# A change to a kernel

A Trainium2 kernel in raw Bass. Each change is traced through the code before it is run; then its result is given, and at the end why.

## The inputs

The reference program's inputs, by name, type and shape:

~~~text
x: float32 [8, 56, 256]
ctx_1024: float32 [8, 1500, 128]
mask_BxS2_bf1: bool [8, 1500]
L0_xattn_Wq: float32 [256, 2048]
L0_xattn_Wk: float32 [128, 2048]
L0_xattn_Wv: float32 [128, 2048]
L0_xattn_Wo: float32 [2048, 256]
L0_xattn_gq: float32 [128]
L0_xattn_gk: float32 [128]
L0_ffn_w_fc: float32 [1024, 256]
L0_ffn_w_proj: float32 [256, 1024]
L1_xattn_Wq: float32 [256, 2048]
L1_xattn_Wk: float32 [128, 1024]
L1_xattn_Wv: float32 [128, 1024]
L1_xattn_Wo: float32 [2048, 256]
L1_ffn_gate_w: float32 [8, 256]
L1_ffn_w_gate: float32 [8, 256, 176]
L1_ffn_w_up: float32 [8, 256, 176]
L1_ffn_w_down: float32 [8, 176, 256]
L1_ffn_sw_gate: float32 [256, 352]
L1_ffn_sw_up: float32 [256, 352]
L1_ffn_sw_down: float32 [352, 256]
~~~

## The kernel

This version passes the check below. Parts that the changes do not touch are left out, as marked.

~~~python
import math
from contextlib import ExitStack
import concourse.bass as bass
from concourse import mybir
ALU = mybir.AluOpType
ACT = mybir.ActivationFunctionType
AX = mybir.AxisListType
F32 = mybir.dt.float32
F16 = mybir.dt.float16
U8 = mybir.dt.uint8
B, SQ, DM = 8, 56, 256
SK, CD = 1500, 128
H, HD = 16, 128
KV1 = 8
KP, KT = 125, 12
NT, TP = 4, 112
TOK = NT * TP
KK = DM // 128
HU = 8
QU = HU * SQ
QJ = QU // TP
NU = B * H // HU
SW = KT * QU
FF = 4 * DM
FO = FF // 128
E, EI = 8, 176
IT = 88
NHT = E * EI // IT
NST = 2 * EI // IT
EXPG = 3
NC = KT // EXPG
CH = EXPG * QU
NSC = 2
SHIFT = 11 * math.log(2.0)
NEG = -1.0e30
def wait(eng, sem, value):
    if isinstance(value, int) and value <= 0:
        return
    eng.wait_ge(sem, value)
def build(nc, x, ctx, mask, Wq0, Wk0, Wv0, Wo0, gq, gk, w_fc, w_proj,
          Wq1, Wk1, Wv1, Wo1, gate_w, w_gate, w_up, w_down, sw_gate, sw_up, sw_down, out):
    with ExitStack() as st:
        def sb(name, shape, dt=F32):
            return st.enter_context(nc.sbuf_tensor(name, shape, dt))
        def ps(name, shape, dt=F32):
            return st.enter_context(nc.psum_tensor(name, shape, dt))
        def sem(name):
            return st.enter_context(nc.semaphore(name))
        ctx_flat = sb("ctx16", [128, B * 2 * KT * CD], F16)[:, :]
        ctx16 = ctx_flat.rearrange("p (b l t c) -> p b l t c", b=B, l=2, t=KT)
        ctxT_flat = sb("ctxT", [128, 2 * B * KT * KP], F16)[:, :]
        ctxT = ctxT_flat.rearrange("p (l b t n) -> p l b t n", l=2, b=B, t=KT)
        S_flat = sb("S", [128, 2 * SW])[:, :]
        S = S_flat.rearrange("p (r n) -> p r n", r=2)
        qk_flat = sb("qk", [128, B * 2 * 2 * QU], F16)[:, :]
        qk = qk_flat.rearrange("p (g b l n) -> p b g l n", b=B, g=2, l=2)
# ... lines 57 to 71 left out
        rden = xn_flat[:, QU:2 * QU]
# ... lines 73 to 79 left out
        shift = sb("shift", [128, 1])
# ... lines 81 to 97 left out
        p_hi = [wbuf[0:KP, SW:SW + CH // 2].bitcast(F16).rearrange("p (t n) -> p t n", t=EXPG),
                xnT[0:KP, :, :].rearrange("p k n -> p (k n)")[:, 0:CH // 2].bitcast(F16)
                .rearrange("p (t n) -> p t n", t=EXPG)]
        def chunk(slot, c):
            return slots[slot][0:KP, c * CH:(c + 1) * CH].rearrange("p (t n) -> p t n", t=EXPG)
        def p_lo(slot, c):
            return slots[slot][0:KP, c * CH:c * CH + CH // 2].bitcast(F16).rearrange("p (t n) -> p t n", t=EXPG)
        def tiles(slot):
            return slots[slot][0:KP].rearrange("p (t n) -> p t n", t=KT)
        def slot_of(l, u):
            return (0, 2)[u % 2] if l == 0 else u % 3
        wq_sb = S0[:, 0:KK * H * HD].rearrange("p (k n) -> p k n", k=KK)
# ... lines 110 to 155 left out
            .rearrange("p (n d) -> p n d", d=DM)
        hT = S_flat[0:IT, 0:(NHT + NST) * TOK] \
            .rearrange("p (n t) -> p n t", t=TOK)
        pk = ps("pk", [128, 2, 1024])
        praw = ps("praw", [128, 2, 512])
        pA = ps("pA", [128, 512])
        pB = ps("pB", [128, 512])
        pA16 = pA[:, :].bitcast(F16)
        pB16 = pB[:, :].bitcast(F16)
        bank = [pk[:, 0, 0:512], pk[:, 0, 512:1024], pk[:, 1, 0:512], pk[:, 1, 512:1024]]
        PV0, DEN0 = pB[:, 0:QU], pA[:, 0:QU]
        def banks1(g):
            return bank[g][:, 0:QU], bank[2 + g][:, 0:QU]
        def fold_bank(l, n):
            return (praw[:, n % 2, :] if l == 0 or n % 4 < 2 else (pA, pB)[n % 2][:, :])[:, 0:TOK]
        ld_x, ld_g, ld_wk, ld_wq, ld_mask = sem("ld_x"), sem("ld_g"), sem("ld_wk"), sem("ld_wq"), sem("ld_mask")
        ld_ctx = [sem(f"ld_ctx{b}") for b in range(B)]
        ld_wvo = [sem(f"ld_wvo{l}") for l in range(2)]
        ld_wo_hi = [sem(f"ld_wo_hi{l}") for l in range(2)]
        ld_ffn, ld_wq1, ld_wk1, ld_moe, ld_wd = sem("ld_ffn"), sem("ld_wq1"), sem("ld_wk1"), sem("ld_moe"), sem("ld_wd")
        idz, consts, chain, pchain = sem("idz"), sem("consts"), sem("chain"), sem("pchain")
        ln_var, ln_rstd, xn_ready, xnT_ps, xnT_ready = (sem("ln_var"), sem("ln_rstd"), sem("xn_ready"),
                                                        sem("xnT_ps"), sem("xnT_ready"))
        ctxT_ps, ctxT_hi, ctxT_lo = sem("ctxT_ps"), sem("ctxT_hi"), sem("ctxT_lo")
        ctx_hi, ctx_lo = sem("ctx_hi"), sem("ctx_lo")
# ... lines 181 to 209 left out
        at = [Attn(0), Attn(1)]
# ... lines 211 to 222 left out
        def _(sp):
# ... lines 224 to 233 left out
            for b in range(2, B):
                wait(sp, ctxT_ps, 3 * (b - 1))
                wait(sp, ctx_lo, b - 1)
                sp.dma_start(stage[0:KP, b % 2], cv[:, b]).then_inc(ld_ctx[b], 16)
            wait(sp, k_ps, NU * KT)
            wait(sp, k_red, NU * KT)
            sp.dma_start(wv_sb, Wv0.rearrange("c (h d) -> c h d", h=H)).then_inc(ld_wvo[0], 16)
            wo0_v = Wo0.rearrange("(h d) n -> d h n", h=H)
            sp.dma_start(wo_lo, wo0_v[:, 0:HU, :]).then_inc(ld_wvo[0], 16)
            wait(sp, at[0].pv, NC * (NU - 1))
            sp.dma_start(wo_hi[0], wo0_v[:, HU:H, :]).then_inc(ld_wo_hi[0], 16)
            wait(sp, at[0].pv, NC * NU)
            sp.dma_start(wfc_sb, w_fc.rearrange("(o p) d -> p o d", p=128)).then_inc(ld_ffn, 16)
            sp.dma_start(wpj_sb, w_proj.rearrange("(o p) d -> p o d", p=128)).then_inc(ld_ffn, 16)
# ... lines 248 to 250 left out
            sp.dma_start(wq_sb, Wq1.rearrange("(k p) n -> p k n", p=128)).then_inc(ld_wq1, 16)
            wait(sp, at[1].pv, NC * (NU - 2))
            sp.dma_start(wv_sb[:, 0:KV1, :], Wv1.rearrange("c (h d) -> c h d", h=KV1)).then_inc(ld_wvo[1], 16)
            wo1_v = Wo1.rearrange("(h d) n -> d h n", h=H)
            sp.dma_start(wo_lo, wo1_v[:, 0:HU, :]).then_inc(ld_wvo[1], 16)
            wait(sp, at[1].pv, NC * (NU - 1))
            sp.dma_start(wo_hi[1], wo1_v[:, HU:H, :]).then_inc(ld_wo_hi[1], 16)
            wait(sp, at[1].raw, NU * KT)
            for e in range(E):
                sp.dma_start(wg_sb[:, e], w_gate[e].rearrange("(k p) i -> p k i", p=128)).then_inc(ld_moe, 16)
# ... lines 261 to 263 left out
            sp.dma_start(gw_sb, gate_w).then_inc(ld_moe, 16)
            wait(sp, at[1].pv, NC * NU)
            sp.dma_start(wd_sb[:, 0:NHT, :], w_down.rearrange("e (a p) d -> p (e a) d", p=IT)).then_inc(ld_wd, 16)
            sp.dma_start(wd_sb[:, NHT:NHT + NST, :], sw_down.rearrange("(a p) d -> p a d", p=IT)).then_inc(ld_wd, 16)
# ... lines 268 to 272 left out
        def _(pool):
# ... lines 274 to 281 left out
            pool.memset(ones16[:, :], 1.0).then_inc(consts, 1)
            pool.memset(shift[:, :], SHIFT).then_inc(consts, 1)
            pool.memset(half_bias[:, B:B + 3, :], 0.0).then_inc(consts, 1)
            pool.wait_ge(consts, 7)
            def ln_pow(n):
                pool.wait_ge(ln_var, n + 1)
                pool.tensor_tensor(lnr[:, :], lnv[:, :], mhalf[0:TP, :].broadcast_to([TP, NT]), ALU.pow).then_inc(ln_rstd, 1)
# ... lines 289 to 295 left out
            def subtract0(u, slot, c):
                pool.tensor_tensor(chunk(slot, c), chunk(slot, c),
                                   msp[:, :].unsqueeze(1).broadcast_to([KP, EXPG, QU]),
                                   ALU.subtract).then_inc(at[0].sub, 1)
            def sum_weights(l, u, slot, c, first):
                a, s = at[l], chunk(slot, c)
                pool.wait_ge(a.exp, NC * u + c + 1)
                steps = (NSC * EXPG - 1) * u
                for t in range(EXPG):
# ... lines 305 to 307 left out
                    if i == 1:
                        if not first:
                            pool.wait_ge(a.pv, NC * u - (0 if l == 0 else NC - 1 - NSC))
                    else:
                        pool.wait_ge(a.dsum, steps + i - 1)
                    pool.tensor_tensor(dacc, s[:, 0, :] if i == 1 else dacc, s[:, t, :], ALU.add).then_inc(a.dsum, 1)
            def low_halves(l, u, slot, c):
                a = at[l]
                pool.wait_ge(a.hi, NC * u + c + 1)
                if c < NSC:
                    pool.wait_ge(a.dsum, (NSC * EXPG - 1) * u + c * EXPG + EXPG - 1)
                pool.tensor_tensor(p_lo(slot, c), chunk(slot, c), p_hi[c % 2], ALU.subtract).then_inc(a.lo, 1)
            def unit0(u, slot, first):
                pool.wait_ge(at[0].msp, u + 1)
                subtract0(u, slot, 0)
                for c in range(NC):
                    if c + 1 < NC:
                        subtract0(u, slot, c + 1)
                    if c < NSC:
                        sum_weights(0, u, slot, c, first)
                    low_halves(0, u, slot, c)
            for g in range(2):
                unit0(g, slot_of(0, g), g == 0)
            with pool.Fori(1, B) as b:
                for g in range(2):
                    unit0(2 * b + g, slot_of(0, g), False)
            pool.wait_ge(at[0].pv, NC * NU)
            pool.wait_ge(mask_ready, 2)
            def mask_context(b):
                for l in range(2):
                    pool.tensor_tensor(ctx16[0:KP, b, l], ctx16[0:KP, b, l],
                                       mask_f[:, b, :].unsqueeze(2).broadcast_to([KP, KT, CD]),
                                       ALU.mult).then_inc(ctx_masked, 1)
# ... lines 341 to 346 left out
            def mask_bias(b, mb):
                pool.tensor_tensor(mbias[:, mb, :], half_bias[:, b, :], half_bias[:, b, :],
                                   ALU.add).then_inc(mbias_ready, 1)
            def unit1(b, g, mb, slot, first=False):
                u = 2 * b + g
                for c in range(NC):
                    if c < NSC:
                        sum_weights(1, u, slot, c, first)
                    low_halves(1, u, slot, c)
                if g == 1:
                    pool.wait_ge(at[1].score, KT * (u + 1))
                    mask_bias(b + 3, mb)
            for b in range(3):
# ... lines 360 to 362 left out
            with pool.Fori(0, 2) as i:
                for k in range(6):
                    unit1(3 * i + 2 + k // 2, k % 2, (2 + k // 2) % 3, slot_of(1, 4 + k))
            pool.wait_ge(at[1].raw, NU * KT)
            pool.memset(tri, 1.0).then_inc(pchain, 1)
            pool.wait_ge(pchain, 1)
# ... lines 369 to 372 left out
        def _(pe):
            def transpose(out_, in_, idn):
                k = in_.shape[0]
                return pe.transpose(out_, in_, idn[0:k, 0:k])
            def stream_T(n, ready, count):
                wait(pe, ready, count)
                for k in range(KK):
                    for j in range(NT):
                        mm = transpose(bank[2 + k][:, j * TP:(j + 1) * TP], xn[:, j, k * 128:(k + 1) * 128], ident)
                    mm.then_inc(xnT_ps, 1)
# ... lines 383 to 390 left out
            def context_T(b):
                pe.wait_ge(ld_ctx[b], 16)
                for q in range(3):
                    n = 3 * b + q
                    wait(pe, ctxT_lo, n - 1)
                    for i in range(4):
                        mm = transpose(praw[:, n % 2, i * KP:(i + 1) * KP], stage[0:KP, b % 2, 4 * q + i, :], ident)
                    mm.then_inc(ctxT_ps, 1)
            stream_T(0, xn_ready, NT)
            def fold(l, g):
                for i in range(HU):
                    n = l * H + g * HU + i
                    wait(pe, qk_lo, n - (1 if l == 0 else 3))
                    h = g * HU + i
                    w = wkT[0][:, h, :] if l == 0 else wkT[1][:, h // 2, :]
                    if l == 0 and i == 0:
                        pe.wait_ge(ctxT_lo, 12 + 12 * g)
                    pe.matmul(fold_bank(l, n), w, qT[l][:, i, :], start=True, stop=True).then_inc(qk_ps, 1)
            def queries(i):
                g, j = i // NT, i % NT
                wait(pe, qn_ready, i - 1)
                for n in range(2):
                    for k in range(KK):
                        mm = pe.matmul(pk[0:TP, i % 2, n * 512:(n + 1) * 512], xnT[:, k, j * TP:(j + 1) * TP],
                                       wq_sb[:, k, g * 1024 + n * 512:g * 1024 + (n + 1) * 512],
                                       start=(k == 0), stop=(k == KK - 1))
                mm.then_inc(q_ps, 1)
# ... lines 418 to 421 left out
            for i in range(2 * NT):
# ... lines 423 to 428 left out
                for n in range(2):
                    m = 2 * i + n
                    wait(pe, qT_ready, m - 1)
                    pt = pA if n == 0 else pB
                    for r in range(4):
                        hh = 4 * n + r
                        mm = transpose(pt[:, r * TP:(r + 1) * TP], qn[:, hh * 128:(hh + 1) * 128], ident)
                    mm.then_inc(qT_ps, 1)
                if i == NT - 1:
                    pe.wait_ge(qT_ready, 2 * NT)
                    fold(0, 0)
            def keys(b, g, before=None):
                u = 2 * b + g
                for t in range(KT):
                    if before:
                        before(t)
                    wait(pe, k_sq, u * KT + t - 1)
                    for n in range(2):
                        o = pk[0:KP, t % 2, n * 512:(n + 1) * 512]
                        c0 = g * 1024 + n * 512
                        for i, (lc, lw) in enumerate(((0, 0), (0, 1), (1, 0))):
                            mm = pe.matmul(o, ctxT[:, lc, b, t, :], wk16[:, lw, c0:c0 + 512],
                                           start=(i == 0), stop=(i == 2))
                    mm.then_inc(k_ps, 1)
            def scores(l, b, g, before=None):
                a, u = at[l], 2 * b + g
                for t in range(KT):
                    if before:
                        before(t)
                    wait(pe, a.score, u * KT + t - 1)
                    for i, (lc, lq) in enumerate(((0, 0), (0, 1), (1, 0))):
                        mm = pe.matmul(praw[0:KP, t % 2, 0:QU], ctxT[:, lc, b, t, :], qk[:, b, g, lq, :],
                                       start=(i == 0), stop=(i == 2))
                    mm.then_inc(a.raw, 1)
            def max_T(l, u):
                a = at[l]
                pe.wait_ge(a.mstep, (KT - 1) * (u + 1))
                for j in range(QJ):
                    mm = transpose(pA[0:TP, j * KP:(j + 1) * KP], macc[:, j * TP:(j + 1) * TP], ident)
                mm.then_inc(a.maccT, 1)
            def max_spread(l, u):
                a = at[l]
                pe.wait_ge(a.mcol, u + 1)
                for j in range(QJ):
                    mm = pe.transpose((pA, pB)[l][0:KP, j * TP:(j + 1) * TP], mcol[:, j:j + 1].broadcast_to([TP, KP]),
                                      ident[0:TP, 0:TP])
                mm.then_inc(a.mbc, 1)
            def weights(l, slot, c, den, stop):
                for t in range(EXPG):
                    pe.matmul(den, ones16[0:KP, :], p_hi[c % 2][:, t, :], start=False, stop=False)
                    mm = pe.matmul(den, ones16[0:KP, :], p_lo(slot, c)[:, t, :], start=False,
                                   stop=stop and t == EXPG - 1)
                return mm
            def attend(l, b, g, slot, c, pv, den, last=False):
                a, u = at[l], 2 * b + g
                if c == 0:
                    wait(pe, a.ac, u - l)
                pe.wait_ge(a.hi, NC * u + c + 1)
                for t in range(EXPG):
                    for lc in range(2):
                        pe.matmul(pv, ctx16[0:KP, b, lc, EXPG * c + t, :], p_hi[c % 2][:, t, :],
                                  start=(c == 0 and t == 0 and lc == 0), stop=False)
                pe.wait_ge(a.lo, NC * u + c + 1)
                for t in range(EXPG):
                    mm = pe.matmul(pv, ctx16[0:KP, b, 0, EXPG * c + t, :], p_lo(slot, c)[:, t, :],
                                   start=False, stop=(c == NC - 1 and t == EXPG - 1))
                if c == (NC - 1 if l == 0 else NSC):
                    if l == 0:
                        wait(pe, a.msp, (NU if last else u + 2))
                    pe.wait_ge(a.dsum, (NSC * EXPG - 1) * (u + 1))
                    pe.matmul(den, ones[0:KP, :], dacc, start=True, stop=False)
                if l == 1 and c >= NSC:
                    mm = weights(l, slot, c, den, c == NC - 1)
                if l == 0 and c == NC - 1:
                    for d in range(NSC, NC):
                        mm = weights(l, slot, d, den, d == NC - 1)
                mm.then_inc(a.pv, 1)
            pe.wait_ge(wk_lo, 1)
            pe.wait_ge(qn_ready, 2 * NT)
            keys(0, 0)
            pe.wait_ge(qT_ready, 4 * NT)
            fold(0, 1)
            pe.wait_ge(qk_lo, H)
            pe.wait_ge(ctx_lo, B)
            def step0(b, g, n):
                u = 2 * b + g
                bp, gp = (b, 0) if g == 1 else (b - 1, 1)
                def in_scores(t):
                    if t == 3 and n != 0:
                        max_spread(0, u - 1)
                    if t == 7 and n not in (0, 1):
                        attend(0, b - 1, g, slot_of(0, g), NC - 1, PV0, DEN0)
                def in_keys(t):
                    if t in (4, 9) and n != 0:
                        attend(0, bp, gp, slot_of(0, gp), t // 5, PV0, DEN0)
                scores(0, b, g, in_scores)
                if n != -1:
                    bn, gn = (b, 1) if g == 0 else (b + 1, 0)
                    keys(bn, gn, in_keys)
                else:
                    in_keys(4)
                    in_keys(9)
                if n != 0:
                    attend(0, bp, gp, slot_of(0, gp), 2, PV0, DEN0)
                    if n != 1:
                        pe.wait_ge(at[0].rden, u - 1)
                max_T(0, u)
            for g in range(2):
                step0(0, g, g)
            with pe.Fori(1, B - 1) as b:
                nc.disable_value_cache = True
                for g in range(2):
                    step0(b, g, None)
                nc.disable_value_cache = False
            step0(B - 1, 0, None)
            step0(B - 1, 1, -1)
            max_spread(0, NU - 1)
            attend(0, B - 1, 0, slot_of(0, 0), NC - 1, PV0, DEN0)
            for c in range(NC):
                if c == NC - 1:
                    pe.wait_ge(at[0].rden, NU - 1)
                attend(0, B - 1, 1, slot_of(0, 1), c, PV0, DEN0, last=True)
            def project(l):
                a = at[l]
                pe.wait_ge(a.ac, NU)
                pe.wait_ge(ld_wvo[l], 32)
                for h in range(H + 1):
                    if h < H:
                        wait(pe, a.oT, h - 1)
                        g, i = h // HU, h % HU
                        w = wv_sb[:, h, :] if l == 0 else wv_sb[:, h // 2, :]
                        pe.matmul(praw[:, h % 2, 0:TOK].rearrange("p (b q) -> p b q", b=B), w,
                                  acT[:, :, g, i * SQ:(i + 1) * SQ],
                                  start=True, stop=True).then_inc(a.oT_ps, 1)
                    if h > 0:
                        pe.wait_ge(a.oT, h)
                        if h == HU + 1:
                            pe.wait_ge(ld_wo_hi[l], 16)
                        w = wo_lo[:, h - 1, :] if h <= HU else wo_hi[l][:, h - 1 - HU, :]
                        for j in range(NT):
                            mm = pe.matmul(bank[j][0:TP, 0:DM], oT[l][:, (h - 1) % 2, j * TP:(j + 1) * TP],
                                           w, start=(h == 1), stop=(h == H))
                        if h == H:
                            mm.then_inc(a.y, 1)
                    if l == 0 and h == HU:
                        pe.wait_ge(wabs, 2)
                        pe.matmul(pA[:, 0:2], ones[:, :], wsum[:, :], start=True, stop=True).then_inc(wsum_ps, 1)
            project(0)
            pe.wait_ge(gam_ready, 1)
# ... lines 578 to 628 left out
            for g in range(2):
                for i in range(HU):
                    m = g * HU + i
                    wait(pe, qT_ready, 16 + m - 1)
                    for k in range(KK):
                        mm = pe.matmul(bank[m % 2][:, 0:TOK], wq_sb[:, k, m * 128:(m + 1) * 128], xnT[:, k, :],
                                       start=(k == 0), stop=(k == KK - 1))
                    mm.then_inc(qT_ps, 1)
# ... lines 637 to 639 left out
            def step1(b, g, slot, n):
                u = 2 * b + g
                def in_scores(t):
                    if t == 2 and n >= 1:
                        max_T(1, u - 1)
                    if t == 5 and n >= 1:
                        if n >= 2:
                            pe.wait_ge(at[1].sub, NC * (u - 1))
                        max_spread(1, u - 1)
                    if t > 0 and t % EXPG == 0 and n >= 2:
                        attend(1, b - 1, g, (slot + 1) % 3, t // EXPG - 1, *banks1(g))
                scores(1, b, g, in_scores)
                if n >= 2:
                    attend(1, b - 1, g, (slot + 1) % 3, NC - 1, *banks1(g))
            for u in range(4):
                step1(u // 2, u % 2, slot_of(1, u), u)
            with pe.Fori(0, 2) as i:
                nc.disable_value_cache = True
                for k in range(6):
                    step1(3 * i + 2 + k // 2, k % 2, slot_of(1, 4 + k), 9)
                nc.disable_value_cache = False
            max_T(1, NU - 1)
            for c in range(NC):
                attend(1, B - 1, 0, slot_of(1, NU - 2), c, *banks1(0))
                if c == 0:
                    pe.wait_ge(at[1].sub, NC * (NU - 1))
                    max_spread(1, NU - 1)
            for c in range(NC):
                attend(1, B - 1, 1, slot_of(1, NU - 1), c, *banks1(1))
            project(1)
            pe.wait_ge(ld_moe, 16 * (2 * E + 3))
            for k in range(KK):
                mm = transpose(pA[:, k * E:(k + 1) * E], gw_sb[:, k * 128:(k + 1) * 128], ident)
# ... lines 673 to 706 left out
        def _(act):
            act.wait_ge(ld_wk, 16)
            act.activation(wk16[:, 0, :], wk_sb, ACT.Copy, scale=16.0).then_inc(wk_hi, 1)
            def context_hi(b):
                for q in range(3):
                    n = 3 * b + q
                    act.wait_ge(ctxT_ps, n + 1)
                    act.activation(ctxT[:, 0, b, 4 * q:4 * q + 4, :].rearrange("p t n -> p (t n)"),
                                   praw[:, n % 2, 0:4 * KP], ACT.Copy).then_inc(ctxT_hi, 1)
            def stream_copy(n):
                for k in range(KK):
                    act.wait_ge(xnT_ps, KK * n + k + 1)
                    act.activation(xnT[:, k, :], bank[2 + k][:, 0:TOK], ACT.Copy).then_inc(xnT_ready, 1)
            stream_copy(0)
            def fold_hi(l, g):
                for i in range(HU):
                    n = l * H + g * HU + i
                    act.wait_ge(qk_ps, n + 1)
                    act.activation(qk[:, :, g, 0, i * SQ:(i + 1) * SQ],
                                   fold_bank(l, n).rearrange("p (b q) -> p b q", b=B),
                                   ACT.Copy).then_inc(qk_hi, 1)
            for g in range(2):
                for j in range(NT):
# ... lines 730 to 735 left out
                    for n in range(2):
                        m = 2 * i + n
                        act.wait_ge(qT_ps, m + 1)
                        if g == 1 and j == 0 and n == 0:
                            act.wait_ge(qk_ps, HU)
                        pt = pA if n == 0 else pB
                        act.activation(qT[0][:, 4 * n:4 * n + 4, j * TP:(j + 1) * TP],
                                       pt[:, 0:4 * TP].rearrange("p (h t) -> p h t", h=4),
                                       ACT.Copy).then_inc(qT_ready, 1)
                if g == 0:
                    fold_hi(0, 0)
            def square(u, t):
                act.wait_ge(k_ps, u * KT + t + 1)
                wait(act, k_red, u * KT + t - 1)
                act.activation(sq[0:KP, t % 2, :], pk[0:KP, t % 2, :], ACT.Square).then_inc(k_sq, 1)
            def exps(l, u, slot, c, first=False):
                a = at[l]
                act.wait_ge(a.sub, u * NC + c + 1)
                act.activation(chunk(slot, c), chunk(slot, c), ACT.Exp, bias=shift[0:KP, :]).then_inc(a.exp, 1)
                if not first or c > 1:
                    act.wait_ge(a.pv, NC * u + (max(0, c - 1) if l == 0 else c - 1))
                act.wait_ge(a.exp, u * NC + c + 1)
                act.activation(p_hi[c % 2], chunk(slot, c), ACT.Copy).then_inc(a.hi, 1)
            def copy_max(u):
                act.wait_ge(at[0].mbc, u + 1)
                act.activation(msp[:, :], pA[0:KP, 0:QU], ACT.Copy).then_inc(at[0].msp, 1)
            def key_r0(u):
                act.wait_ge(k_var, u + 1)
                act.activation(ktmp[:, :, :], ssq[:, :, :], ACT.Ln).then_inc(k_ln, 1)
                act.wait_ge(k_ln, u + 1)
                act.activation(krstd[:, :, :], ktmp[:, :, :], ACT.Exp, scale=-0.5).then_inc(k_r0, 1)
            act.wait_ge(wkT_ps, 4)
            act.wait_ge(wk_lo, 1)
            for t in range(KT):
                square(0, t)
            key_r0(0)
            act.wait_ge(ctx_lo, B)
            fold_hi(0, 1)
            def step0(b, g, n):
                u = 2 * b + g
                def exps0(c):
                    if n != 0:
                        exps(0, u - 1, slot_of(0, 1 - g), c, n == 1)
                if n != 0:
                    copy_max(u - 1)
                exps0(0)
                for t in range(KT):
                    if n != -1:
                        square(u + 1, t)
                    if t in (1, 6, 10):
                        exps0((1, 6, 10).index(t) + 1)
                if n != -1:
                    key_r0(u + 1)
            for g in range(2):
                step0(0, g, g)
            with act.Fori(1, B - 1) as b:
                for g in range(2):
                    step0(b, g, None)
            step0(B - 1, 0, None)
            step0(B - 1, 1, -1)
            copy_max(NU - 1)
            for c in range(NC):
                exps(0, NU - 1, slot_of(0, 1), c)
            def project(l):
                a = at[l]
                for h in range(H):
                    act.wait_ge(a.oT_ps, h + 1)
                    act.activation(oT[l][:, h % 2, :], praw[:, h % 2, 0:TOK], ACT.Copy).then_inc(a.oT, 1)
                    if l == 0 and h in (3, 5):
                        i = (h - 3) // 2
                        act.wait_ge(ld_ffn, 32)
                        wait(act, wabs, i)
                        act.activation(wabs_out, (wfc_sb, wpj_sb)[i].rearrange("p o d -> p (o d)"), ACT.Abs,
                                       accum_out=wsum[:, i:i + 1]).then_inc(wabs, 1)
            project(0)
            for k in range(KK):
                act.wait_ge(xnT_ps, KK + k + 1)
                act.activation(zT[:, 0, k, :], bank[2 + k][:, 0:TOK], ACT.Copy).then_inc(zT_hi, 1)
            act.wait_ge(gam_ready, 1)
            for j in range(NT):
                act.wait_ge(h_ps, j + 1)
                act.activation(hbuf[:, j, :], pk[0:TP, j % 2, :], ACT.Gelu, scale=gam[0:TP, 0:1]).then_inc(h_act, 1)
            for o in range(FO):
                act.wait_ge(hT_ps, o + 1)
                act.activation(hT16[:, 0, o, :], praw[:, o % 2, 0:TOK], ACT.Copy).then_inc(hT_hi, 1)
            for k in range(KK):
                act.wait_ge(xnT_ps, 2 * KK + k + 1)
                act.activation(xnT[:, k, :], bank[2 + k][:, 0:TOK], ACT.Copy).then_inc(xnT_ready, 1)
            for g in range(2):
                for i in range(HU):
                    m = g * HU + i
                    act.wait_ge(qT_ps, 16 + m + 1)
                    if g == 1 and i == 0:
                        act.wait_ge(qk_ps, H + HU)
                    act.activation(qT[1][:, i, :], bank[m % 2][:, 0:TOK], ACT.Copy).then_inc(qT_ready, 1)
                fold_hi(1, g)
            def step1(b, g, mb, slot, n):
                a, u = at[1], 2 * b + g
                if g == 0:
                    act.wait_ge(mbias_ready, b + 1)
                for t in range(KT):
                    if n >= 3 and t % EXPG == 0:
                        act.wait_ge(a.pv, NC * (u - 3) + t // EXPG + 1)
                    act.wait_ge(a.raw, u * KT + t + 1)
                    act.activation(tiles(slot)[:, t, :], praw[0:KP, t % 2, 0:QU], ACT.Identity,
                                   bias=mbias[:, mb, t:t + 1], scale=float(HD) ** -0.5).then_inc(a.score, 1)
                    if t % EXPG == EXPG - 1:
                        c = t // EXPG
                        if c < NC - 1 and n >= 2:
                            exps(1, u - 2, (slot + 1) % 3, c + 1, n == 2)
                        if c == NC - 1 and n >= 1:
                            exps(1, u - 1, (slot + 2) % 3, 0, n == 1)
            for u in range(4):
                step1(u // 2, u % 2, u // 2, slot_of(1, u), u)
            with act.Fori(0, 2) as i:
                for k in range(6):
                    step1(3 * i + 2 + k // 2, k % 2, (2 + k // 2) % 3, slot_of(1, 4 + k), 9)
            for c in range(1, NC):
                exps(1, NU - 2, slot_of(1, NU - 2), c)
            for c in range(NC):
                exps(1, NU - 1, slot_of(1, NU - 1), c)
            project(1)
            for k in range(KK):
                act.wait_ge(xnT_ps, 3 * KK + k + 1)
                act.activation(xnT[:, k, :], bank[2 + k][:, 0:TOK], ACT.Copy).then_inc(xnT_ready, 1)
            act.wait_ge(lg_sub, 1)
            act.activation(ex, lg, ACT.Exp).then_inc(lg_exp, 1)
            for n in range(NHT + NST):
                act.wait_ge(gu_ps, n + 1)
                wait(act, moeh, n - 1)
                act.activation(sil[:, n % 2, :], bank[2 * (n % 2)][0:IT, 0:TOK], ACT.Silu).then_inc(silu, 1)
        @block.vector
        def _(dve):
            links = [0]
            def link(ins):
                links[0] += 1
                ins.then_inc(chain, 1)
                dve.wait_ge(chain, links[0])
# ... lines 874 to 901 left out
            def context_lo(b):
                for q in range(3):
                    n = 3 * b + q
                    dve.wait_ge(ctxT_hi, n + 1)
                    dve.tensor_tensor(ctxT[:, 1, b, 4 * q:4 * q + 4, :].rearrange("p t n -> p (t n)"),
                                      praw[:, n % 2, 0:4 * KP],
                                      ctxT[:, 0, b, 4 * q:4 * q + 4, :].rearrange("p t n -> p (t n)"),
                                      ALU.subtract).then_inc(ctxT_lo, 1)
            def fold_lo(l, g):
                for i in range(HU):
                    n = l * H + g * HU + i
                    dve.wait_ge(qk_hi, n + 1)
                    dve.tensor_tensor(qk[:, :, g, 1, i * SQ:(i + 1) * SQ],
                                      fold_bank(l, n).rearrange("p (b q) -> p b q", b=B),
                                      qk[:, :, g, 0, i * SQ:(i + 1) * SQ], ALU.subtract).then_inc(qk_lo, 1)
            for g in range(2):
                for j in range(NT):
# ... lines 919 to 934 left out
            dve.tensor_scalar(half_bias[:, 0:B, :], mask_f[:, :, :], -NEG / 2, NEG / 2, ALU.mult,
                              ALU.add).then_inc(mask_ready, 1)
            def key_sum(u, t):
                dve.wait_ge(k_sq, u * KT + t + 1)
                dve.tensor_reduce(ssq[:, t, :], sq[0:KP, t % 2, :].rearrange("p (h d) -> p h d", h=HU),
                                  AX.X, ALU.add).then_inc(k_red, 1)
            def key_var(u):
                dve.wait_ge(k_red, KT * (u + 1))
                dve.tensor_scalar(ssq[:, :, :], ssq[:, :, :], 1.0 / 256.0, HD * 1e-5, ALU.mult,
                                  ALU.add).then_inc(k_var, 1)
            def max_step(l, u, slot, t):
                a = at[l]
                s = tiles(slot)
                dve.wait_ge(a.score, u * KT + t + 1)
                if t > 1:
                    dve.wait_ge(a.mstep, u * (KT - 1) + t - 1)
                else:
                    wait(dve, a.maccT, u)
                dve.tensor_tensor(macc[:, :], s[:, 0, :] if t == 1 else macc[:, :], s[:, t, :],
                                  ALU.max).then_inc(a.mstep, 1)
            def max_col(l, u):
                a = at[l]
                dve.wait_ge(a.maccT, u + 1)
                dve.tensor_reduce(mcol[:, :], pA[0:TP, 0:QJ * KP].rearrange("p (j s) -> p j s", j=QJ), AX.X,
                                  ALU.max).then_inc(a.mcol, 1)
            def subtract(l, u, slot, c):
                a = at[l]
                if c == 0:
                    dve.wait_ge(a.mbc, u + 1)
                s = chunk(slot, c)
                dve.tensor_tensor(s, s, pB[0:KP, 0:QU].unsqueeze(1).broadcast_to([KP, EXPG, QU]),
                                  ALU.subtract).then_inc(a.sub, 1)
            def finish(l, b, g, pv, den):
                a, u = at[l], 2 * b + g
                dve.wait_ge(a.pv, NC * (u + 1))
                if isinstance(u, int):
                    wait(dve, a.ac, u)
                dve.reciprocal(rden, den).then_inc(a.rden, 1)
                dve.wait_ge(a.rden, u + 1)
                dve.tensor_tensor(acT[:, b, g, :], pv, rden, ALU.mult).then_inc(a.ac, 1)
            def key_newton(u):
                r0, t, v = krstd[:, :, :], ktmp[:, :, :], ssq[:, :, :]
                dve.wait_ge(k_r0, u + 1)
                dve.scalar_tensor_tensor(out=t, in0=r0, scalar=-0.5, in1=r0, op0=ALU.mult,
                                         op1=ALU.mult).then_inc(k_newton, 1)
                dve.wait_ge(k_newton, 2 * u + 1)
                dve.tensor_tensor(t, t, v, ALU.mult).then_inc(k_newton, 1)
                dve.wait_ge(k_newton, 2 * u + 2)
                dve.scalar_tensor_tensor(out=r0, in0=t, scalar=1.5, in1=r0, op0=ALU.add,
                                         op1=ALU.mult).then_inc(k_rstd, 1)
            for t in range(KT):
                key_sum(0, t)
            key_var(0)
            fold_lo(0, 1)
            key_newton(0)
            def step0(b, g, n):
                a, u = at[0], 2 * b + g
                s = tiles(slot_of(0, g)).rearrange("p t (h q) -> p t h q", h=HU)
                dve.wait_ge(k_rstd, u + 1)
                if n == 0:
                    dve.wait_ge(qT_ps, 4 * NT)
                    dve.wait_ge(qk_ps, H)
                for t in range(KT):
                    if n not in (0, 1) and t % EXPG == 0 and t // EXPG < NC - 1:
                        dve.wait_ge(a.pv, NC * (u - 2) + (t // EXPG + 1 if t // EXPG < NSC else NC))
                    dve.wait_ge(a.raw, u * KT + t + 1)
                    dve.tensor_tensor(s[:, t, :, :], praw[0:KP, t % 2, 0:QU].rearrange("p (h q) -> p h q", h=HU),
                                      krstd[:, t, :].unsqueeze(2).broadcast_to([KP, HU, SQ]),
                                      ALU.mult).then_inc(a.score, 1)
                if n not in (0, 1):
                    finish(0, b - 1, g, PV0, DEN0)
                m = 1
                if n != -1:
                    for t in range(KT):
                        key_sum(u + 1, t)
                        if t in (3, 6, 9):
                            max_step(0, u, slot_of(0, g), m)
                            m += 1
                    key_var(u + 1)
                for t in range(m, KT):
                    max_step(0, u, slot_of(0, g), t)
                if n != -1:
                    key_newton(u + 1)
                max_col(0, u)
            for g in range(2):
                step0(0, g, g)
            with dve.Fori(1, B - 1) as b:
                for g in range(2):
                    step0(b, g, None)
            step0(B - 1, 0, None)
            step0(B - 1, 1, -1)
            for g in range(2):
                finish(0, B - 1, g, PV0, DEN0)
            def residual(l):
                dve.wait_ge(at[l].y, 1)
                for j in range(NT):
                    dve.tensor_tensor(x_sb[:, j, :], bank[j][0:TP, 0:DM], x_sb[:, j, :],
                                      ALU.add).then_inc(at[l].x, 1)
                dve.wait_ge(at[l].x, NT)
            dve.wait_ge(wsum_ps, 1)
            inv = 1.0 / float(FF * DM)
            dve.tensor_scalar(gam[:, :], pA[:, 0:2], inv, None, ALU.mult).then_inc(gam_ready, 1)
            dve.wait_ge(gam_ready, 1)
            dve.tensor_scalar(thr[:, 0, :], gam[:, :], 1e-6, 0.5, ALU.add, ALU.mult)
# ... lines 1039 to 1046 left out
            for q in range(8):
                dve.wait_ge(ternT_ps, q + 1)
                pt = (pA16 if q % 2 == 0 else pB16)[:, 0:512]
                if q < 4:
                    dve.tensor_copy(fcT[:, q // 2, 512 * (q % 2):512 * (q % 2) + 512], pt).then_inc(ternT, 1)
# ... lines 1052 to 1054 left out
            def clip_absmax(src, j, ready):
                dve.tensor_scalar(src[:, j, :], src[:, j, :], amx[:, j:j + 1], namx[:, j:j + 1],
                                  ALU.min, ALU.max).then_inc(ready, 1)
            def absmax(src):
                for j in range(NT):
                    dve.tensor_reduce(amx[:, j:j + 1], src[:, j, :], AX.X, ALU.max)
                    s = dve.tensor_reduce(namx[:, j:j + 1], src[:, j, :], AX.X, ALU.min)
                link(s)
                link(dve.scalar_tensor_tensor(out=namx[:, :], in0=amx[:, :], scalar=-1.0, in1=namx[:, :],
                                              op0=ALU.mult, op1=ALU.min))
                link(dve.tensor_scalar(amx[:, :], namx[:, :], -1.0, None, ALU.mult))
# ... lines 1066 to 1100 left out
            for q in range(2):
                dve.wait_ge(wkT_ps, 5 + q)
                dve.tensor_copy(wkT[1][:, 4 * q:4 * q + 4, :],
                                (pA if q == 0 else pB)[:, :].rearrange("p (h c) -> p h c", h=4)).then_inc(wkT_ready, 1)
            normalise(4, x_sb, xn, 1e-5, xn_ready)
            for g in range(2):
                fold_lo(1, g)
            def step1(b, g, slot, n):
                u = 2 * b + g
                if n >= 2:
                    subtract(1, u - 2, (slot + 1) % 3, NC - 1)
                if n >= 1:
                    max_col(1, u - 1)
                for t in range(1, KT):
                    max_step(1, u, slot, t)
                    if t == 2 and n >= 3:
                        bf, gf = (b - 1, 0) if g == 1 else (b - 2, 1)
                        finish(1, bf, gf, *banks1(gf))
                    if t in (4, 7, 10) and n >= 1:
                        subtract(1, u - 1, (slot + 2) % 3, t // EXPG - 1)
# ... lines 1121 to 1171 left out
_INS = ['x', 'ctx_1024', 'mask_BxS2_bf1', 'L0_xattn_Wq', 'L0_xattn_Wk', 'L0_xattn_Wv', 'L0_xattn_Wo',
# ... lines 1173 to 1175 left out
def kernel(**inputs):
# ... lines 1177 to 1182 left out
    for name in _INS:
# ... lines 1184 to 1187 left out
        args.append(nc.dram_tensor(f"in_{name}_dram", a.shape, _mybir.dt.from_np(a.dtype), kind="ExternalInput").ap())
    out = nc.dram_tensor("out_dram", (B, SQ, DM), F32, kind="ExternalOutput").ap()
# ... lines 1190 to 1193 left out
~~~

## The check

Each version is built for the chip and then run in the instruction-level simulator with its race detector on. The run must end, and the outputs must be finite and agree with the reference within bounds. A version can fail by a data race, a semaphore race, a deadlock, NaN or inf, wrong values, a read of memory that it has not written, or a refusal by the build. The simulator fills memory that was never written with NaN and refuses most reads of bytes that still belong to an earlier tile.

## Change 1, to the kernel above

~~~diff
--- before.py
+++ after.py
@@ -165,7 +165,9 @@
         bank = [pk[:, 0, 0:512], pk[:, 0, 512:1024], pk[:, 1, 0:512], pk[:, 1, 512:1024]]
         PV0, DEN0 = pB[:, 0:QU], pA[:, 0:QU]
         def banks1(g):
-            return bank[g][:, 0:QU], bank[2 + g][:, 0:QU]
+            return bank[g][:, 0:QU], bank[2][:, 0:QU]
+        def raw_bank(l, t):
+            return (praw[:, t % 2, :] if l == 0 else (praw[:, 0, :], praw[:, 1, :], bank[3])[t % 3])[0:KP, 0:QU]
         def fold_bank(l, n):
             return (praw[:, n % 2, :] if l == 0 or n % 4 < 2 else (pA, pB)[n % 2][:, :])[:, 0:TOK]
         ld_x, ld_g, ld_wk, ld_wq, ld_mask = sem("ld_x"), sem("ld_g"), sem("ld_wk"), sem("ld_wq"), sem("ld_mask")
@@ -442,6 +444,7 @@
                 for t in range(KT):
                     if before:
                         before(t)
+                    nc.disable_value_cache = True
                     wait(pe, k_sq, u * KT + t - 1)
                     for n in range(2):
                         o = pk[0:KP, t % 2, n * 512:(n + 1) * 512]
@@ -450,14 +453,15 @@
                             mm = pe.matmul(o, ctxT[:, lc, b, t, :], wk16[:, lw, c0:c0 + 512],
                                            start=(i == 0), stop=(i == 2))
                     mm.then_inc(k_ps, 1)
+                    nc.disable_value_cache = False
             def scores(l, b, g, before=None):
                 a, u = at[l], 2 * b + g
                 for t in range(KT):
                     if before:
                         before(t)
-                    wait(pe, a.score, u * KT + t - 1)
+                    wait(pe, a.score, u * KT + t - (1 if l == 0 else 2))
                     for i, (lc, lq) in enumerate(((0, 0), (0, 1), (1, 0))):
-                        mm = pe.matmul(praw[0:KP, t % 2, 0:QU], ctxT[:, lc, b, t, :], qk[:, b, g, lq, :],
+                        mm = pe.matmul(raw_bank(l, t), ctxT[:, lc, b, t, :], qk[:, b, g, lq, :],
                                        start=(i == 0), stop=(i == 2))
                     mm.then_inc(a.raw, 1)
             def max_T(l, u):
@@ -481,6 +485,7 @@
                 return mm
             def attend(l, b, g, slot, c, pv, den, last=False):
                 a, u = at[l], 2 * b + g
+                nc.disable_value_cache = True
                 if c == 0:
                     wait(pe, a.ac, u - l)
                 pe.wait_ge(a.hi, NC * u + c + 1)
@@ -495,6 +500,8 @@
                 if c == (NC - 1 if l == 0 else NSC):
                     if l == 0:
                         wait(pe, a.msp, (NU if last else u + 2))
+                    else:
+                        wait(pe, a.rden, u)
                     pe.wait_ge(a.dsum, (NSC * EXPG - 1) * (u + 1))
                     pe.matmul(den, ones[0:KP, :], dacc, start=True, stop=False)
                 if l == 1 and c >= NSC:
@@ -503,6 +510,7 @@
                     for d in range(NSC, NC):
                         mm = weights(l, slot, d, den, d == NC - 1)
                 mm.then_inc(a.pv, 1)
+                nc.disable_value_cache = False
             pe.wait_ge(wk_lo, 1)
             pe.wait_ge(qn_ready, 2 * NT)
             keys(0, 0)
@@ -514,9 +522,11 @@
                 u = 2 * b + g
                 bp, gp = (b, 0) if g == 1 else (b - 1, 1)
                 def in_scores(t):
-                    if t == 3 and n != 0:
+                    if t == 2 and n != 0:
+                        max_T(0, u - 1)
+                    if t == 4 and n != 0:
                         max_spread(0, u - 1)
-                    if t == 7 and n not in (0, 1):
+                    if t == 8 and n not in (0, 1):
                         attend(0, b - 1, g, slot_of(0, g), NC - 1, PV0, DEN0)
                 def in_keys(t):
                     if t in (4, 9) and n != 0:
@@ -530,23 +540,17 @@
                     in_keys(9)
                 if n != 0:
                     attend(0, bp, gp, slot_of(0, gp), 2, PV0, DEN0)
-                    if n != 1:
-                        pe.wait_ge(at[0].rden, u - 1)
-                max_T(0, u)
             for g in range(2):
                 step0(0, g, g)
             with pe.Fori(1, B - 1) as b:
-                nc.disable_value_cache = True
                 for g in range(2):
                     step0(b, g, None)
-                nc.disable_value_cache = False
             step0(B - 1, 0, None)
             step0(B - 1, 1, -1)
+            max_T(0, NU - 1)
             max_spread(0, NU - 1)
             attend(0, B - 1, 0, slot_of(0, 0), NC - 1, PV0, DEN0)
             for c in range(NC):
-                if c == NC - 1:
-                    pe.wait_ge(at[0].rden, NU - 1)
                 attend(0, B - 1, 1, slot_of(0, 1), c, PV0, DEN0, last=True)
             def project(l):
                 a = at[l]
@@ -654,10 +658,8 @@
             for u in range(4):
                 step1(u // 2, u % 2, slot_of(1, u), u)
             with pe.Fori(0, 2) as i:
-                nc.disable_value_cache = True
                 for k in range(6):
                     step1(3 * i + 2 + k // 2, k % 2, slot_of(1, 4 + k), 9)
-                nc.disable_value_cache = False
             max_T(1, NU - 1)
             for c in range(NC):
                 attend(1, B - 1, 0, slot_of(1, NU - 2), c, *banks1(0))
@@ -748,14 +750,18 @@
                 act.wait_ge(k_ps, u * KT + t + 1)
                 wait(act, k_red, u * KT + t - 1)
                 act.activation(sq[0:KP, t % 2, :], pk[0:KP, t % 2, :], ACT.Square).then_inc(k_sq, 1)
-            def exps(l, u, slot, c, first=False):
+            def exponential(l, u, slot, c):
+                act.wait_ge(at[l].sub, u * NC + c + 1)
+                act.activation(chunk(slot, c), chunk(slot, c), ACT.Exp, bias=shift[0:KP, :]).then_inc(at[l].exp, 1)
+            def high_half(l, u, slot, c, first=False):
                 a = at[l]
-                act.wait_ge(a.sub, u * NC + c + 1)
-                act.activation(chunk(slot, c), chunk(slot, c), ACT.Exp, bias=shift[0:KP, :]).then_inc(a.exp, 1)
                 if not first or c > 1:
                     act.wait_ge(a.pv, NC * u + (max(0, c - 1) if l == 0 else c - 1))
                 act.wait_ge(a.exp, u * NC + c + 1)
                 act.activation(p_hi[c % 2], chunk(slot, c), ACT.Copy).then_inc(a.hi, 1)
+            def exps(l, u, slot, c, first=False):
+                exponential(l, u, slot, c)
+                high_half(l, u, slot, c, first)
             def copy_max(u):
                 act.wait_ge(at[0].mbc, u + 1)
                 act.activation(msp[:, :], pA[0:KP, 0:QU], ACT.Copy).then_inc(at[0].msp, 1)
@@ -782,10 +788,11 @@
                 for t in range(KT):
                     if n != -1:
                         square(u + 1, t)
-                    if t in (1, 6, 10):
-                        exps0((1, 6, 10).index(t) + 1)
+                    if t in (1, 6):
+                        exps0((1, 6).index(t) + 1)
                 if n != -1:
                     key_r0(u + 1)
+                exps0(NC - 1)
             for g in range(2):
                 step0(0, g, g)
             with act.Fori(1, B - 1) as b:
@@ -837,14 +844,15 @@
                     if n >= 3 and t % EXPG == 0:
                         act.wait_ge(a.pv, NC * (u - 3) + t // EXPG + 1)
                     act.wait_ge(a.raw, u * KT + t + 1)
-                    act.activation(tiles(slot)[:, t, :], praw[0:KP, t % 2, 0:QU], ACT.Identity,
+                    act.activation(tiles(slot)[:, t, :], raw_bank(1, t), ACT.Identity,
                                    bias=mbias[:, mb, t:t + 1], scale=float(HD) ** -0.5).then_inc(a.score, 1)
-                    if t % EXPG == EXPG - 1:
-                        c = t // EXPG
-                        if c < NC - 1 and n >= 2:
-                            exps(1, u - 2, (slot + 1) % 3, c + 1, n == 2)
-                        if c == NC - 1 and n >= 1:
-                            exps(1, u - 1, (slot + 2) % 3, 0, n == 1)
+                    c = t // EXPG + 1
+                    v, sv, c = (u - 2, (slot + 1) % 3, c) if c < NC else (u - 1, (slot + 2) % 3, 0)
+                    if n >= (2 if c > 0 else 1):
+                        if t % EXPG == 0:
+                            exponential(1, v, sv, c)
+                        if t % EXPG == 1:
+                            high_half(1, v, sv, c, n == (2 if c > 0 else 1))
             for u in range(4):
                 step1(u // 2, u % 2, u // 2, slot_of(1, u), u)
             with act.Fori(0, 2) as i:
@@ -998,24 +1006,21 @@
                     if n not in (0, 1) and t % EXPG == 0 and t // EXPG < NC - 1:
                         dve.wait_ge(a.pv, NC * (u - 2) + (t // EXPG + 1 if t // EXPG < NSC else NC))
                     dve.wait_ge(a.raw, u * KT + t + 1)
-                    dve.tensor_tensor(s[:, t, :, :], praw[0:KP, t % 2, 0:QU].rearrange("p (h q) -> p h q", h=HU),
+                    dve.tensor_tensor(s[:, t, :, :], raw_bank(0, t).rearrange("p (h q) -> p h q", h=HU),
                                       krstd[:, t, :].unsqueeze(2).broadcast_to([KP, HU, SQ]),
                                       ALU.mult).then_inc(a.score, 1)
+                    if t == 1 and n != 0:
+                        max_col(0, u - 1)
                 if n not in (0, 1):
                     finish(0, b - 1, g, PV0, DEN0)
-                m = 1
+                for t in range(KT):
+                    if n != -1:
+                        key_sum(u + 1, t)
+                    if t > 0:
+                        max_step(0, u, slot_of(0, g), t)
                 if n != -1:
-                    for t in range(KT):
-                        key_sum(u + 1, t)
-                        if t in (3, 6, 9):
-                            max_step(0, u, slot_of(0, g), m)
-                            m += 1
                     key_var(u + 1)
-                for t in range(m, KT):
-                    max_step(0, u, slot_of(0, g), t)
-                if n != -1:
                     key_newton(u + 1)
-                max_col(0, u)
             for g in range(2):
                 step0(0, g, g)
             with dve.Fori(1, B - 1) as b:
@@ -1023,6 +1028,7 @@
                     step0(b, g, None)
             step0(B - 1, 0, None)
             step0(B - 1, 1, -1)
+            max_col(0, NU - 1)
             for g in range(2):
                 finish(0, B - 1, g, PV0, DEN0)
             def residual(l):
~~~

### Trace

1. The diff, in order.
 - `banks1`: both groups' layer-1 denominators go to `bank[2]`.
 - `raw_bank`: layer 0 keeps two `praw` banks; layer 1 rotates `praw[0]`, `praw[1]`, `bank[3]`.
 - `keys`, `attend`: `disable_value_cache` is toggled locally, and taken out of the two PE loops.
 - `scores`: the layer-1 wait is one lower, with the new destination.
 - `attend`: a layer-1 wait `a.rden >= u` before the denominator.
 - PE `step0`: `max_T(u-1)` at t=2 of the next step, `max_spread` at t=4, `attend` of chunk 3 at t=8; two `rden` waits are gone; a tail `max_T` is added.
 - ACT: `exps` is split in two; layer-0 chunk 3 follows `key_r0`; the layer-1 halves fall at t%3==0 and t%3==1.
 - DVE: `max_col(u-1)` after score t=1, `key_sum` and `max_step` interleaved, a tail `max_col`.

2. Layer-1 raw rotation. KT=12 is a multiple of 3, so tile t reuses the bank of tile t-3. That tile's score makes the count u*12+t-2, the exact wait. At u=0, t=2 there is no wait. The earlier user of `bank[3]` is `stream_T`, read by ACT into `xnT[:,1]`; the query matmuls consume that data before the scores. At u=5, t=0 the wait is 58, which is tile 9 of unit 4, the last user of `praw[0]`. Each slice is 125 x 448 fp32, within one bank.

3. Does anything else use `bank[3]` during the layer-1 scores? `banks1` now gives PV in banks 0 and 1 and the denominator in bank 2. `max_T` uses `pA`, `max_spread(1)` uses `pB`. Afterwards `project(1)` writes all four banks behind `a.ac >= NU`, which depends on every score read. The bank is free.

4. Shared `bank[2]`. Unit v writes den at c=2 (`start=True`) and c=3, both in PE step v+2, so two units' groups never interleave. Before the start, `a.rden >= v` says that the reciprocal of v-1 has completed. PV of v goes to `bank[v%2]` behind `a.ac >= v-1`, meaning v-2 is finished. For v=0 the integer wait is skipped and nobody reads den yet. No overlap remains.

5. Can the new `rden` wait deadlock? In PE step u, `attend(u-2, c=2)` comes at t=9 and needs rden u-2. DVE step u calls `finish(u-3)` after `max_step(2)`: for u=5, (b-1,0) is unit 2. It needs pv 4(u-2), reached at the end of PE step u-1, and score u*12+3, available well before t=9. In the tail, unit 14 needs `finish(13)` (pv 56, complete after step 15), and unit 15 needs `finish(14)` (pv 60, complete after unit 14's c=3). The DVE tail is left out; `ac` waits 13 and 14 already constrain it.

6. Layer-1 ACT split, step u. The t values 0, 3, 6, 9 give (u-2,1), (u-2,2), (u-2,3), (u-1,0), the former order, so the `exp` counts stay monotone. Their `sub` needs: chunks 1 and 2 come from DVE step u-1 at t=7 and t=10; chunk 3 is the first act of DVE step u; (u-1,0) comes at DVE t=4, needing score u*12+5, already produced by ACT t=4.

7. The high halves at t=1, 4, 7, 10 wait pv 4(u-2)+0, +1, +2, +3. PE supplies these at the end of step u-1, then before tiles 3, 6 and 9. ACT waits for raw of tiles 4, 7 and 10 anyway, which PE issues later than those attends. In turn `attend` c=1 at t=6 needs hi from ACT t=1, c=2 at t=9 from t=4, and c=3 after t=11 from t=7. c=0 at t=3 needs hi from step u-1's t=10. No cycle. `p_hi[0]` is rewritten at +3, after chunk 2's weights read it; `p_hi[1]` for chunk 1 waits for the previous unit's c=3. The `first` flags map to n==2 and n==1 as before.

8. Layer 0, `pA` after the removed `rden` wait. DEN of u-2 is written at PE step u, t=8, and read by `finish(u-2)` after DVE's scores. The next writer is `max_T(u)` in step u+1, waiting `mstep >= 11(u+1)`. DVE issues unit u's `max_step`s after `finish`, which itself waits on `a.rden`. The mstep wait therefore carries the order. For the tail, `attend(15,c=0)` waits `ac >= 15`, which follows the reciprocal of unit 14, so the second removed wait is covered too.

9. `pA` versus `copy_max`: DEN at t=8 waits `msp >= u`. In step 1 there is no such attend. `max_T(1)` in step 2 follows `attend(0,c=0)`, which waited hi, itself reached through msp, Pool's sub and exp. Ordered. `max_spread` waits `mcol`, so the transposed maxima are already read.

10. Does `max_col(u-1)` inside the score loop block? DVE has produced scores 0 and 1; PE issues tiles 0 and 1 (t=1 waits u*12), then `max_T(u-1)`, needing only mstep 11u from DVE's previous step. PE tile 3 waits u*12+2, satisfied. `max_step(u,1)` waits `maccT >= u`, already passed, so `macc` is not overwritten early.

11. Is t=8 too late for chunk 3? DVE at t=6 waits pv 4(u-2)+4. PE tile 7 needs score u*12+6, tiles 0 to 5, all done. PE then reaches before(8) and issues the attend before waiting u*12+7. It fits with no slack. That attend needs hi chunk 3 of u-2 from the end of ACT step u-1, which needs `k_var(u)` from DVE step u-1, and msp u, from spread at t=4. Neither needs DVE t=6 of step u.

12. ACT layer 0, step u: hi chunk 0 needs pv 4(u-1), from t=8; chunk 2 after square 6 needs attend c=0, before key 4; chunk 3 needs attend c=1, before key 9. PE's c=2 after the keys has hi chunk 2. `copy_max` still comes after `exps0(3)` waited for all the previous unit's subtractions, so `msp` is safe. In the last step, n=-1, the squares vanish and all four chunks still run; then `max_T(15)`, spread, `copy_max(15)`, and msp 16 releases unit 14's c=3.

13. DVE keys: `key_sum` and `max_step` interleave without new PE needs; `key_var` precedes `key_newton`; ACT's `key_r0` precedes the moved exps, so `k_r0` is not held up. `krstd` is overwritten only after `k_var`, which follows every score multiply.

14. Value cache: score waits and `ctxT`/`qk` addresses are now cached in the PE loops. The other engines' loops already run with the cache on and recompute from `b`. Whether PE's registers suffice is not decidable from the printed lines; the local disabling around `attend` and `keys` limits the amount.

15. Weighing: no fault found. The riskiest new access is the shared `bank[2]` denominator, closed by `wait(pe, a.rden, u)`; the tightest schedule point is t=8, closed by PE's wait of u*12+6 at tile 7. The residual risk is register use in the build and the unseen DVE tail. The forecast is a pass.

Verdict before the run: it passes the check (chance of passing: 84 in 100).

### Result

The version passed the check.

## Why change 1 passed

A near version failed with a data race:

~~~text
PsumBankConflict: PSUM bank conflict (core 0): PE WRITE(pk) and the earlier DVE READ(pk) both use PSUM bank 2, partitions 0-31, and nothing orders them: the earlier instruction is DVE instruction #939 and engine PE is only synchronized with DVE instructions through #936.
Prior Instruction I-13643 : DVE Reciprocal wait:S[pv1]>=4 out=[dt.float32@xn_set+448:[[1024, 128], [1, 448]]] in=[dt.float32@pk_set+1024:[[2048, 128], [1, 448]]]  update:S[rden1]++1
[cut]
~~~

From that version to this one:

~~~diff
--- before.py
+++ after.py
@@ -501,4 +501,6 @@
                     if l == 0:
                         wait(pe, a.msp, (NU if last else u + 2))
+                    else:
+                        wait(pe, a.rden, u)
                     pe.wait_ge(a.dsum, (NSC * EXPG - 1) * (u + 1))
                     pe.matmul(den, ones[0:KP, :], dacc, start=True, stop=False)
~~~

The riskiest edit makes both layer-1 groups share one denominator bank: `return bank[g][:, 0:QU], bank[2][:, 0:QU]`. PV still alternates between banks 0 and 1, so `wait(pe, a.ac, u - l)` protects it. For unit u that wait covers only the finish of unit u-2, and for unit 1 its value is 0 and it is skipped. The passing kernel used `bank[2 + g]`, whose previous user was also unit u-2, so the same wait was enough for the denominator.

With one shared bank, the previous reader is unit u-1's `dve.reciprocal(rden, den)`. The added `wait(pe, a.rden, u)` stands before `pe.matmul(den, ones[0:KP, :], dacc, start=True, stop=False)` and needs u completed reciprocals.

The near version lacks that wait. Its message names a DVE Reciprocal waiting for `pv1` >= 4, which is unit 0's finish, reading `pk` at element 1024, bank 2. The PE writer is likely unit 1's opening denominator matmul, in step 3 before tile 9. PE was synchronized only through DVE #936, likely `max_col(1, 2)`: two `max_step` calls separate it from reciprocal #939.

The message gives the conflict. The Trainium skill's PSUM page states the same rule, that two engines on one bank and quadrant must be ordered. The near version's effect on a chip is not run.

The trace in hindsight. The forecast was right. Step 4 decided it: it finds that the shared bank needs unit v-1's reciprocal done and that `a.rden >= v` supplies it; step 5 shows that the new wait closes no cycle in the printed steps.

One statement is false. Step 5 says of the tail that "`ac` waits 13 and 14 already constrain it". Those waits cover the finishes of units 12 and 13. The new waits are `rden` 14 and 15, which need the reciprocals of units 13 and 14, one unit later each. That the DVE tail supplies them rested on left-out lines; the pass settles it.

Step 14 left open whether the PE registers suffice with the value cache on; the build and the pass settle that. Step 11's tight point at t=8 holds on recount: `u * 12 + 6` at tile 7 needs tiles 0 to 5 only.

To carry over. When alternating PSUM banks are merged into one, recount which unit last read the merged bank, and check that the writer waits for that reader's completion; a wait sized for two banks is one unit short.
